# Pipelined quantised attention layer, Mamba layer and expert-gated multi-head attention

A Trainium2 kernel in raw Bass, and a series of changes to it. Each change is traced through the code, then its result is given.

Each call of `turn` runs up to four works on different jobs at once: `prep`, `heads`, `post`, and either `front` or `mamba`. `nc.Fori` loops repeat the full turns. Inside a turn every engine walks `STEPS` steps in its own queue: the PE fills PSUM banks with scores, turned probabilities, projections and numbered pieces, `scalar` takes banks out and does the exponentials, and `vector` does maxima, copies, normalisation and scans. For unit u, `scores(u)` and `softmax(u)` stand in step u, the `probT` copy in step u + 2 and `attend(u)` in step u + 3. Counting semaphores such as `score`, `prob`, `turned`, `attended`, `extra_full` and `extra_free` order the engines, and `link` makes an engine wait for its own instruction.

## The inputs

The reference program's inputs, by name, type and shape:

~~~text
L0_attn_x: float32 [8, 512, 128]
L0_attn_W: float32 [256, 128]
L0_ffn_weight: float32 [128, 128]
L0_ffn_bias: float32 [128]
L1_attn_W_in: float32 [128, 512]
L1_attn_conv_w: float32 [256, 1, 4]
L1_attn_conv_b: float32 [256]
L1_attn_W_x: float32 [256, 96]
L1_attn_W_dt: float32 [64, 256]
L1_attn_b_dt: float32 [256]
L1_attn_A_log: float32 [256, 16]
L1_attn_D_param: float32 [256]
L1_attn_W_out: float32 [256, 128]
L1_ffn_Wq: float32 [16, 64, 128]
L1_ffn_Wk: float32 [16, 64, 128]
L1_ffn_Wv: float32 [8, 64, 128]
L1_ffn_Ws: float32 [16, 8, 128]
L1_ffn_Wd: float32 [16, 8, 128]
L1_ffn_Wo: float32 [8, 128, 64]
~~~

## The kernel

This version passes the check below. Parts that the changes do not touch are left out, as marked.

~~~python
from contextlib import ExitStack
import concourse.bass as bass
from concourse import mybir
F32 = mybir.dt.float32
F32R = mybir.dt.float32r
U32 = mybir.dt.uint32
ALU = mybir.AluOpType
ACT = mybir.ActivationFunctionType
X = mybir.AxisListType.X
P = 128
LN_EPS = 1e-5
NEG = -3.0e38
QBLOCK = 32
FP6_MAX = 7.5
ROUND = 1.5 * 2.0 ** 20
DT_MIN, DT_MAX = 0.001, 0.1
def macaron_kernel(nc, x, L0_W, L0_w, L0_b, W_in, conv_w, conv_b, W_x, W_dt, b_dt, A_log, D_par,
                   W_out, Wq, Wk, Wv, Ws, Wd, Wo, out):
    B, S, D = x.shape
    J = S // P
    H, DH, _ = Wq.shape
    E = Wv.shape[0]
    DI = conv_w.shape[0]
    HALVES = DI // P
    NS = A_log.shape[1]
    RANK = W_dt.shape[0]
    XD = W_x.shape[1]
    CONV = conv_w.shape[2]
    NQ = D // QBLOCK
    JOBS = 2 * B + 3
    TV = P // E
    TO = P // H
    GV = S // TV
    GO = S // TO
    ctx = ExitStack()
    with ctx:
        def sb(name, shape, dt=F32, at=ctx):
            return at.enter_context(nc.sbuf_tensor(name, shape, dt))
        sems = {}
        def sem(name):
            if name not in sems:
                sems[name] = ctx.enter_context(nc.semaphore(name))
            return sems[name]
        ps = ctx.enter_context(nc.psum_tensor("ps", [P, 8, 512], F32))
# ... lines 45 to 49 left out
        v_d = nc.dram_tensor("v_d", (JOBS, S, H * DH), F32).ap()
        x_in = nc.dram_tensor("x_in", (JOBS, S, D), F32).ap()
        x_res = nc.dram_tensor("x_res", (JOBS, S, D), F32).ap()
        pv_d = nc.dram_tensor("pv_d", (S, E * DH), F32).ap()
        mix_d = nc.dram_tensor("mix_d", (S, E * H), F32).ap()
        at_d = nc.dram_tensor("at_d", (JOBS, S, H * DH), F32).ap()
        mo_d = nc.dram_tensor("mo_d", (JOBS, S, H * E), F32).ap()
# ... lines 57 to 84 left out
            def link(ins):
                n[0] += 1
                ins.then_inc(s, 1)
                eng.wait_ge(s, n[0])
# ... lines 89 to 113 left out
        QUANT_PARTS = 15
# ... lines 115 to 118 left out
            def wide(a):
                return a.rearrange("p (n a) -> p n a", a=1).broadcast_to([P, n, QBLOCK])
# ... lines 121 to 268 left out
        NCV, NCO = 8, 8
        VG, OG = GV // NCV, GO // NCO
        UNITS = H * J
        STEPS = UNITS + 6
        NB = 3
        QH = H // 4
        QW = QH * DH
        TOP_PARTS = 7
        UN = NS * HALVES
        NSC, NDC = 5, 3
        PIECES = {
            "post": [(4 + 2 * c, "omix", c) for c in range(NCO)] + [(21, "out", 0)],
            "prep": [(8, "norm", 0), (12, "gate", 0), (14, "gate", 1)] + [(22 + 2 * j, "value", j) for j in range(J)]
            + [(38 + 3 * c, "vmix", c) for c in range(NCV)],
            "front": [(19, "f_z", 0), (21, "f_lin", 0), (27, "f_norm", 0), (29, "f_key", 0), (30, "f_val", 0)]
            + [(32 + j, "f_score", j) for j in range(J)] + [((39, 40, 42, 43)[j], "f_turn", j) for j in range(J)]
            + [(45, "f_att", 0), (60, "f_z", 1), (62, "f_lin", 1)],
            "mamba": [(5, "m_norm", 0)] + [((6, 7, 9, 10)[c], "m_xz", c) for c in range(2 * HALVES)]
            + [(13, "m_dbl", 0)] + [(15 + 2 * c, "m_dt", c) for c in range(HALVES)] + [(UNITS, "m_out", 0)],
        }
        STEP_OF = {(what, c): step for pieces in PIECES.values() for step, what, c in pieces}
        NORM_AT, M_NORM_AT = 4, 1
        TOP_AT = (STEP_OF["gate", 1] + 2, 32)
        MIX_AT = TOP_AT[0] + 2 * TOP_PARTS
        CONV_AT, Z_AT, SILU_AT, DT_AT = 8, 13, 11, 19
        SCAN_AT = [22 + v * 38 // UN for v in range(UN)]
        PROJECT_AT = {h: J * h - 5 if h >= 2 else 0 for h in range(1, H + 1)}
        F_NORM_AT = (1, 24, 48)
        F_QUANT_AT = [[4 + i for i in range(QUANT_PARTS)], [51 + i // 2 for i in range(QUANT_PARTS)]]
        dbl_d = nc.dram_tensor("dbl_d", (2 * NS, S), F32).ap()
        with ExitStack() as ph:
            def t(name, shape, dt=F32):
                return sb("h_" + name, shape, dt, at=ph)
            x_prep = t("x_prep", [P, J, D])
            x_post = t("x_post", [P, J, D])
            nT = t("nT", [P, S])
            nT_next = t("nT_next", [P, 2, S], F32R)
            nT_now = t("nT_now", [P, 2, S], F32R)
            gates = t("gates", [P, 2, J, H * E])
            g_top = t("g_top", [P, J * H])
# ... lines 309 to 324 left out
            qT = t("qT", [P, 2, 2, S], F32R)
            prob = t("prob", [P, NB, S])
            probT = t("probT", [P, NB, S])
            nmax = t("nmax", [P, H, J])
# ... lines 329 to 331 left out
            TB, VB, PB, EB = 2, 4, 5, 6
            fb, mb = {}, {}
            def front_buffers(at):
                for name, shape in (("x", [P, J, D]), ("nrm", [P, J, D]), ("stats", [P, J, 6]), ("mv", [P, J, 2]),
                                    ("var_e", [P, J]), ("rstd", [P, J]), ("z", [P, J * NQ, QBLOCK]),
                                    ("p2", [P, J * NQ, QBLOCK]), ("mg", [P, J * NQ, QBLOCK]),
                                    ("t", [P, J * NQ, QBLOCK]), ("sc", [P, J * NQ]), ("rs", [P, J * NQ]),
                                    ("srcT", [P, S]), ("keyT", [P, S]), ("val", [P, J, D]), ("prob", [P, J, S]),
                                    ("probT", [P, J, S]), ("nmax", [P, J]), ("den", [P, J]), ("rden", [P, J])):
                    fb[name] = sb("f_" + name, shape, at=at)
# ... lines 342 to 346 left out
                                    ("stats", [P, J, 6]), ("mv", [P, J, 2]), ("var_e", [P, J]), ("rstd", [P, J])):
                    mb[name] = sb("m_" + name, shape, at=at)
            def rows(a, s):
                return a[bass.ds(s, 1)].rearrange("a (j p) c -> p (a j) c", p=P)
            def turn(heads=None, prep=None, post=None, front=None, mamba=None, last=False):
                works = {"heads": heads, "prep": prep, "post": post, "front": front, "mamba": mamba}
                works = {name for name, s in works.items() if s is not None}
                projected = [h for h in range(1, H + 1) if ("prep" if h == H else "heads") in works]
                order = sorted(p for name in works & set(PIECES) for p in PIECES[name])
                assert all(a[0] < b[0] for a, b in zip(order, order[2:]))
                num = {(what, c): k + 1 for k, (_, what, c) in enumerate(order)}
                def by_act(v):
                    return "mamba" in works and (v % 2 == 1 or SCAN_AT[0] - 4 <= v < SCAN_AT[-1])
                def wait_probT(pe, v):
                    mine = [w for w in range(v + 1) if by_act(w) == by_act(v)]
                    pe.wait_ge(sem("probT_act" if by_act(v) else "probT_dve"), len(mine))
                def by_pool(v):
                    return v % 4 != 0
                def wait_drive(eng, v):
                    mine = [w for w in range(v + 1) if by_pool(w) == by_pool(v)]
                    eng.wait_ge(sem("drive_pool" if by_pool(v) else "drive_dve"), len(mine))
                def drive(eng, v):
                    n, h = divmod(v, HALVES)
                    if n == 0:
                        eng.wait_ge(sem("dtx"), 1)
                    eng.wait_ge(sem(f"b_in{n % 2}"), 16 * (n // 2 + 1))
                    if v >= NSC and v - NSC < HALVES:
                        eng.wait_ge(sem("read"), v - NSC + 1)
                    elif v >= NSC:
                        eng.wait_ge(sem("summed"), v - NSC - HALVES + 1)
                    eng.tensor_tensor(mb["scan"][:, v % NSC, :], mb["xpad"][:, h, CONV - 1:],
                                      mb["b_rows"][:, n % 2, :], ALU.mult).then_inc(sem("drive_pool" if by_pool(v) else "drive_dve"), 1)
                with nc.Block() as block:
                    @block.sync
                    def _(sp):
                        def v_load(q):
                            if q >= 2:
                                sp.wait_ge(sem("attended"), J * QH * (q - 1))
                            sp.dma_start(v_sb[:, q % 2, :, :], rows(v_d, heads)[:, :, q * QW:(q + 1) * QW]
                                         ).then_inc(sem(f"v_in{q}"), 16)
                        def att_store(q):
                            sp.wait_ge(sem("att"), QH * (q + 1))
                            sp.dma_start(rows(at_d, heads)[:, :, q * QW:(q + 1) * QW], att[:, q % 2, :, :]
                                         ).then_inc(sem(f"att_out{q % 2}"), 16)
                        def att2_load(c):
# ... lines 392 to 397 left out
                        def pv_store(j):
                            sp.wait_ge(sem("extra_free"), num["value", j])
                            sp.dma_start(pv_d[j * P:(j + 1) * P, :], pv[:, j % 2, :]).then_inc(sem(f"pv_out{j % 2}"), 16)
# ... lines 401 to 418 left out
                        def c_load(n):
                            if n >= 2:
                                sp.wait_ge(sem("read"), HALVES * (n - 1))
                            sp.dma_start(mb["c_rows"][:, n % 2, :], dbl_d[NS + n:NS + n + 1, :].broadcast_to([P, S])
                                         ).then_inc(sem(f"c_in{n % 2}"), 16)
                        if "prep" in works:
                            sp.dma_start(x_prep[:, :, :], rows(x_in, prep)).then_inc(sem("x_prep_in"), 16)
                        if "mamba" in works:
                            sp.dma_start(mb["x"][:, :, :], rows(x_res, mamba - B)).then_inc(sem("x_mamba_in"), 16)
                        if "front" in works:
                            sp.dma_start(fb["x"][:, :, :], rows(x, front - 1)).then_inc(sem("x_front_in"), 16)
                        for u in range(STEPS):
                            if "heads" in works:
                                for q in range(4):
                                    if u == (0, 0, J * QH + 4, 2 * J * QH + 4)[q]:
# ... lines 434 to 436 left out
                            if "post" in works:
# ... lines 438 to 445 left out
                                if u == STEP_OF["out", 0] + 3:
                                    sp.wait_ge(sem("x_post"), 1)
                                    sp.dma_start(out[B - 1:B].rearrange("a (j p) c -> p (a j) c", p=P) if last
                                                 else rows(x_res, post), x_post[:, :, :]).then_inc(sem("x_out"), 16)
                            if "mamba" in works:
                                if u == STEP_OF["m_dbl", 0] + 2:
                                    sp.wait_ge(sem("extra_free"), num["m_dbl", 0])
# ... lines 453 to 481 left out
                        if "mamba" in works:
                            sp.wait_ge(sem("x_mamba"), 1)
                            sp.dma_start(rows(x_in, mamba), mb["x"][:, :, :]).then_inc(sem("x_out"), 16)
                        if "front" in works:
                            sp.wait_ge(sem("x_front"), 1)
                            sp.dma_start(rows(x_in, front), fb["x"][:, :, :]).then_inc(sem("x_out"), 16)
                        n_x = len(works & {"post", "mamba", "front"}) + last
                        if n_x:
# ... lines 490 to 498 left out
                    def _(pool):
# ... lines 500 to 521 left out
                        def add(v):
                            h = v % HALVES
                            if v > HALVES:
                                pool.wait_ge(sem("summed"), v - HALVES - 1)
                            pool.wait_ge(sem("read"), v + 1)
                            pool.tensor_tensor(mb["y"][:, h, :], mb["y"][:, h, :], mb["scan"][:, v % NSC, :],
                                               ALU.add).then_inc(sem("summed"), 1)
# ... lines 529 to 557 left out
                    def _(pe):
# ... lines 559 to 562 left out
                        def project(h):
# ... lines 564 to 566 left out
                            if h == H:
                                pe.wait_ge(sem("nT_split"), 1)
                            elif n == 0:
                                pe.wait_ge(sem("nT_now"), 1)
                            three_passes(ps[:, PB, :], lambda i: A_split[:, i, h % H, :],
                                         nT_next if h == H else nT_now).then_inc(sem("projected"), 1)
                        def scores(u):
                            h, j = divmod(u, J)
                            if u == 0:
                                pe.wait_ge(sem("nT_now"), 1)
                            if j == 0 and h >= 1:
                                pe.wait_ge(sem("q_lo"), h)
                            if u >= 2:
                                pe.wait_ge(sem("prob"), u - 1)
                            three_passes(ps[:, u % 2, :], lambda i: qT[:, h % 2, i, j * P:(j + 1) * P],
                                         nT_now).then_inc(sem("score"), 1)
                        def turn_probs(u):
                            pe.wait_ge(sem("prob"), u + 1)
                            if u >= 2:
                                wait_probT(pe, u - 2)
# ... lines 587 to 696 left out
                        for u in range(STEPS):
                            if "heads" in works:
                                if 2 <= u < UNITS + 2:
                                    turn_probs(u - 2)
                                if u < UNITS:
                                    scores(u)
                            for h in projected:
                                if u == PROJECT_AT[h]:
                                    project(h)
                            if "heads" in works and 3 <= u < UNITS + 3:
                                attend(u - 3)
                            for k, (step, what, c) in enumerate(order):
                                if step == u:
                                    piece(k, what, c)
                    @block.scalar
                    def _(act):
                        def take_q(h):
                            act.wait_ge(sem("projected"), projected.index(h) + 1)
                            if h >= 2 and "heads" in works:
                                act.wait_ge(sem("score"), J * (h - 1))
                            act.activation(qT[:, h % 2, 0, :], ps[:, PB, :], ACT.Copy).then_inc(sem("q_hi"), 1)
                        def softmax(u):
                            h, j = divmod(u, J)
                            act.wait_ge(sem("row_max"), u + 1)
                            if u >= NB:
                                act.wait_ge(sem("turned"), u - NB + 1)
                            act.activation(prob[:, u % NB, :], ps[:, u % 2, :], ACT.Exp, bias=nmax[:, h, j:j + 1],
                                           accum_out=den[:, h, j:j + 1]).then_inc(sem("prob"), 1)
                        def decay_of(v):
                            n, h = divmod(v, HALVES)
# ... lines 727 to 730 left out
                            act.activation(mb["decay"][:, v % NDC, :], mb["th"][:, h, :], ACT.Exp,
                                           scale=A_neg[:, h, n:n + 1]).then_inc(sem("decay"), 1)
                        def take(k, what, c):
                            act.wait_ge(sem("extra_full"), k + 1)
                            bank = ps[:, EB + k % 2, :]
                            if what == "out":
                                ins = act.activation(out_half[:, :, :].rearrange("p j c -> p (j c)"), bank, ACT.Copy, scale=0.5)
                            elif what == "norm":
                                ins = act.activation(nT[:, :], bank, ACT.Copy)
                            elif what == "gate":
                                act.activation(gates[:, :, 2 * c:2 * c + 2, :],
                                               bank.rearrange("p (j a c) -> p a j c", j=2, a=2), ACT.Copy)
                                ins = act.activation(g_sig[:, 2 * c:2 * c + 2, :],
                                                     bank.rearrange("p (j a c) -> p j a c", j=2, a=2)[:, :, 0, :],
                                                     ACT.Tanh, scale=0.5)
                            elif what == "value":
                                if c >= 2:
                                    act.wait_ge(sem(f"pv_out{c % 2}"), 16 * (c // 2))
                                ins = act.activation(pv[:, c % 2, :], bank, ACT.Copy)
                            elif what == "vmix":
                                if c >= 2:
                                    act.wait_ge(sem(f"v_out{c % 2}"), 16 * (c // 2))
                                ins = act.activation(v_mixed[:, c % 2, :, :].rearrange("p g d -> p (g d)"), bank, ACT.Copy)
                            elif what == "omix":
                                view = bank.rearrange("p (g e t) -> p e g t", g=OG, t=TO)
                                for o in range(2):
                                    to = aT[o * DH:(o + 1) * DH, :, c * OG * TO:(c + 1) * OG * TO]
                                    ins = act.activation(to.rearrange("p e (g t) -> p e g t", t=TO),
                                                         view[o * DH:(o + 1) * DH, o:E:2, :, :], ACT.Copy)
                            elif what == "m_norm":
                                ins = act.activation(mb["nT"][:, :], bank, ACT.Copy)
                            elif what == "m_xz" and c < HALVES:
                                ins = act.activation(mb["xpad"][:, c, CONV - 1:], bank, ACT.Copy)
                            elif what == "m_xz":
                                act.activation(mb["zs"][:, c - HALVES, :], bank, ACT.Copy)
                                ins = act.activation(mb["y"][:, c - HALVES, :], bank, ACT.Tanh, scale=0.5)
                            elif what == "m_dbl":
                                ins = act.activation(mb["x_dbl"][:, :], bank[0:XD, :], ACT.Copy)
                            elif what == "m_dt":
                                act.wait_ge(sem("conv_silu"), 1)
                                ins = act.activation(mb["th"][:, c, :], bank, ACT.Tanh, bias=b_dt_h[:, c:c + 1], scale=0.5)
                            elif what in ("f_z", "f_norm"):
                                ins = act.activation(fb["srcT"][:, :], bank, ACT.Copy)
                            elif what == "f_lin":
                                ins = act.activation(fb["t"][:, :, :].rearrange("p n b -> p (n b)"), bank, ACT.Copy, scale=0.5)
                            elif what == "f_att":
                                ins = act.activation(fb["t"][:, :, :].rearrange("p n b -> p (n b)"), bank, ACT.Copy)
                            elif what == "f_key":
                                ins = act.activation(fb["keyT"][:, :], bank, ACT.Copy)
                            elif what == "f_val":
                                ins = act.activation(fb["val"][:, :, :].rearrange("p j c -> p (j c)"), bank, ACT.Copy)
                            elif what in ("f_score", "f_turn"):
                                w = (c + 1) * P
                                ins = act.activation(fb["prob" if what == "f_score" else "probT"][:, c, 0:w], bank[:, 0:w],
                                                     ACT.Copy)
                            else:
                                assert what == "m_out"
                                ins = act.activation(mb["nrm"][:, :, :].rearrange("p j c -> p (j c)"), bank, ACT.Copy)
                            ins.then_inc(sem("extra_free"), 1)
                        for u in range(STEPS):
                            if "heads" in works:
                                if 2 <= u < UNITS + 2 and by_act(u - 2):
                                    act.wait_ge(sem("turned"), u - 1)
                                    if u - 2 >= NB:
                                        act.wait_ge(sem("attended"), u - 1 - NB)
                                    act.activation(probT[:, (u - 2) % NB, :], ps[:, TB + u % 2, :], ACT.Copy
                                                   ).then_inc(sem("probT_act"), 1)
                                if u < UNITS:
                                    softmax(u)
                            for h in projected:
                                if u == PROJECT_AT[h] + 1:
                                    take_q(h)
                            for k, (step, what, c) in enumerate(order):
                                if step + 1 == u:
                                    take(k, what, c)
                            if "front" in works:
                                for j in range(J):
                                    if u == STEP_OF["f_score", j] + 4:
                                        w = (j + 1) * P
                                        act.wait_ge(sem("f_row_max"), j + 1)
                                        act.activation(fb["prob"][:, j, 0:w], fb["prob"][:, j, 0:w], ACT.Exp,
                                                       bias=fb["nmax"][:, j:j + 1],
                                                       accum_out=fb["den"][:, j:j + 1]).then_inc(sem("f_prob"), 1)
                            if "mamba" in works:
                                if u == SILU_AT - 1:
                                    act.wait_ge(sem("conv"), 1)
                                    act.activation(mb["th"][:, :, :], mb["conv"][:, :, :], ACT.Tanh,
                                                   scale=0.5).then_inc(sem("conv_tanh"), 1)
                                for v in range(UN):
                                    if u == SCAN_AT[v] - 1:
                                        decay_of(v)
                    @block.vector
                    def _(dve):
                        link = links(dve, "dve_chain")
                        def row_max(u):
                            h, j = divmod(u, J)
                            dve.wait_ge(sem("score"), u + 1)
                            dve.tensor_reduce(nmax[:, h, j:j + 1], ps[:, u % 2, :], X, ALU.max,
                                              negate=True).then_inc(sem("row_max"), 1)
                        def head_done(h):
                            q = h // QH
                            link(dve.reciprocal(rden[:, h, :], den[:, h, :]))
                            if h % QH == 0 and q >= 2:
                                dve.wait_ge(sem(f"att_out{q % 2}"), 16)
                            dve.wait_ge(sem("attended"), J * (h + 1))
                            dve.tensor_tensor(
                                att[:, q % 2, :, h % QH * DH:(h % QH + 1) * DH],
                                ps[:, VB, :].rearrange("p (j d) -> p j d", j=J)[:, :, h % 2 * DH:(h % 2 + 1) * DH],
                                rden[:, h, :].rearrange("p (j a) -> p j a", a=1).broadcast_to([P, J, DH]),
                                ALU.mult).then_inc(sem("att"), 1)
                        def top2(a, n):
                            r, i = divmod(n, TOP_PARTS)
                            JH = J * H
                            g = (gates[:, a] if r == 0 else g_rest)[:, :, :].rearrange("p j (h e) -> p (j h) e", e=E)
                            top = g_top[:, :].rearrange("p (n a) -> p n a", a=1).broadcast_to([P, JH, E])
                            fk = first_key[:, :].rearrange("p (a e) -> p a e", a=1).broadcast_to([P, JH, E])
                            key = g_key[:, :, :]
                            pick = chosen[:, a, :, :].rearrange("p j (h e) -> p (j h) e", e=E)
                            if i == 0:
                                link(dve.tensor_reduce(g_top[:, :], g, X, ALU.max))
                            elif i == 1:
                                link(dve.tensor_tensor(key, g, top, ALU.is_equal))
                            elif i == 2:
                                link(dve.tensor_tensor(key, key, fk, ALU.mult))
                            elif i == 3:
                                link(dve.tensor_reduce(g_top[:, :], key, X, ALU.max))
                            elif i == 4:
                                link(dve.tensor_tensor(key, key, top, ALU.is_equal))
                            elif i == 5 and r == 0:
                                link(dve.tensor_copy(pick, key))
                            elif i == 5:
                                dve.tensor_tensor(pick, pick, key, ALU.add).then_inc(sem("chosen"), 1)
                                dve.wait_ge(sem("chosen"), a + 1)
                            else:
                                link(dve.scalar_tensor_tensor(
                                    out=g_rest[:, :, :].rearrange("p j c -> p (j c)"),
                                    in0=key.rearrange("p n e -> p (n e)"), scalar=NEG,
                                    in1=gates[:, a, :, :].rearrange("p j c -> p (j c)"), op0=ALU.mult, op1=ALU.add))
                        def mix_gates():
                            link(dve.tensor_scalar(g_sig[:, :, :], g_sig[:, :, :], 0.5, 0.5, ALU.mult, ALU.add))
                            for j in range(J):
                                ins = dve.tensor_tensor(mix[:, j, :, :].rearrange("p e h -> p h e"),
                                                        g_sig[:, j, :].rearrange("p (h e) -> p h e", e=E),
                                                        chosen[:, 0, j, :].rearrange("p (h e) -> p h e", e=E), ALU.mult)
                            ins.then_inc(sem("mix"), 1)
                        def front_step(u):
                            x_, z, t_ = fb["x"], fb["z"], fb["t"][:, :, :].rearrange("p n b -> p (n b)")
                            flat = x_[:, :, :].rearrange("p j c -> p (j c)")
                            if u == F_NORM_AT[0]:
                                dve.wait_ge(sem("x_front_in"), 16)
                            for k in range(3):
                                if F_NORM_AT[k] <= u < F_NORM_AT[k] + 3:
                                    layer_norm(dve, link, x_, k, "f_ln", fb, part=u - F_NORM_AT[k],
                                               done=sem("f_normed") if k == 1 else None)
                            for k in range(2):
                                for i in range(QUANT_PARTS):
                                    if u == F_QUANT_AT[k][i]:
                                        quantise_part(dve, link, fb["nrm"][:, :, :].rearrange(
                                            "p j (n b) -> p (j n) b", b=QBLOCK), fb, i, sem("quantised"))
                                if u == STEP_OF["f_z", k]:
                                    link(dve.tensor_tensor(
                                        x_[:, :, :], x_[:, :, :],
                                        half_b[:, :].rearrange("p (a c) -> p a c", a=1).broadcast_to([P, J, D]), ALU.add))
                                if u == STEP_OF["f_lin", k] + 2:
                                    dve.wait_ge(sem("extra_free"), num["f_lin", k])
                                    ins = dve.tensor_tensor(flat, flat, t_, ALU.add)
                                    if k == 0:
                                        link(ins)
                                    else:
                                        ins.then_inc(sem("x_front"), 1)
                            if u == STEP_OF["f_norm", 0]:
                                dve.wait_ge(sem("f_normed"), 1)
                                link(dve.tensor_tensor(x_[:, :, :], x_[:, :, :], fb["nrm"][:, :, :], ALU.add))
                            for j in range(J):
                                w = (j + 1) * P
                                if u == STEP_OF["f_score", j] + 2:
                                    dve.wait_ge(sem("extra_free"), num["f_score", j])
                                    link(dve.tensor_tensor(fb["prob"][:, j, w - P:w], fb["prob"][:, j, w - P:w],
                                                           causal[:, :], ALU.add))
                                if u == STEP_OF["f_score", j] + 3:
                                    dve.tensor_reduce(fb["nmax"][:, j:j + 1], fb["prob"][:, j, 0:w], X, ALU.max,
                                                      negate=True).then_inc(sem("f_row_max"), 1)
                            if u == STEP_OF["f_turn", J - 1]:
                                dve.wait_ge(sem("f_prob"), J)
                                link(dve.reciprocal(fb["rden"][:, :], fb["den"][:, :]))
                            if u == STEP_OF["f_att", 0] + 2:
                                dve.wait_ge(sem("extra_free"), num["f_att", 0])
                                for j in range(J):
                                    ins = dve.scalar_tensor_tensor(out=x_[:, j, :], in0=t_[:, j * D:(j + 1) * D],
                                                                   scalar=fb["rden"][:, j:j + 1], in1=x_[:, j, :],
                                                                   op0=ALU.mult, op1=ALU.add)
                                link(ins)
# ... lines 923 to 946 left out
                        def scan(v):
                            dve.wait_ge(sem("decay"), v + 1)
                            wait_drive(dve, v)
                            place = mb["scan"][:, v % NSC, :]
                            dve.tensor_tensor_scan(place, mb["decay"][:, v % NDC, :], place, 0.0,
                                                   ALU.mult, ALU.add).then_inc(sem("state"), 1)
                        def read(v):
                            n, h = divmod(v, HALVES)
                            dve.wait_ge(sem(f"c_in{n % 2}"), 16 * (n // 2 + 1))
                            dve.wait_ge(sem("state"), v + 1)
                            place = mb["scan"][:, v % NSC, :]
                            dve.tensor_tensor(mb["y"][:, h, :] if n == 0 else place, place, mb["c_rows"][:, n % 2, :],
                                              ALU.mult).then_inc(sem("read"), 1)
                        def gate_y():
                            dve.wait_ge(sem("summed"), UN - HALVES)
                            for h in range(HALVES):
                                ins = dve.scalar_tensor_tensor(out=mb["y"][:, h, :], in0=mb["conv"][:, h, :],
                                                               scalar=D_sb[:, h:h + 1], in1=mb["y"][:, h, :],
                                                               op0=ALU.mult, op1=ALU.add)
                            link(ins)
                            dve.tensor_tensor(mb["y"][:, :, :], mb["y"][:, :, :], mb["zs"][:, :, :],
                                              ALU.mult).then_inc(sem("y_gated"), 1)
                        if "heads" in works:
                            dve.tensor_copy(nT_now[:, :, :], nT_next[:, :, :]).then_inc(sem("nT_now"), 1)
                        for u in range(STEPS):
                            if "heads" in works:
                                if u >= 4 and (u - 4) % J == J - 1 and (u - 4) // J < H:
                                    head_done((u - 4) // J)
                                if 2 <= u < UNITS + 2 and not by_act(u - 2):
                                    dve.wait_ge(sem("turned"), u - 1)
                                    if u - 2 >= NB:
                                        dve.wait_ge(sem("attended"), u - 1 - NB)
                                    dve.tensor_copy(probT[:, (u - 2) % NB, :], ps[:, TB + u % 2, :]
                                                    ).then_inc(sem("probT_dve"), 1)
                                if u < UNITS:
                                    row_max(u)
                            for h in projected:
                                if u == PROJECT_AT[h] + 2:
                                    dve.wait_ge(sem("q_hi"), projected.index(h) + 1)
                                    dve.tensor_tensor(qT[:, h % 2, 1, :], ps[:, PB, :], qT[:, h % 2, 0, :].bitcast(F32),
                                                      ALU.subtract).then_inc(sem("q_lo"), 1)
                            if "prep" in works:
                                if u == STEP_OF["norm", 0] + 2:
                                    dve.wait_ge(sem("extra_free"), num["norm", 0])
                                    if "heads" in works:
                                        dve.wait_ge(sem("nT_now"), 1)
                                    link(dve.tensor_copy(nT_next[:, 0, :], nT[:, :]))
                                    dve.tensor_tensor(nT_next[:, 1, :], nT[:, :], nT_next[:, 0, :].bitcast(F32),
                                                      ALU.subtract).then_inc(sem("nT_split"), 1)
                                if u == NORM_AT:
                                    dve.wait_ge(sem("x_prep_in"), 16)
                                if NORM_AT <= u < NORM_AT + 3:
                                    layer_norm(dve, link, x_prep, 0, "ln", ln, part=u - NORM_AT, done=sem("normed"))
                                if u == TOP_AT[0]:
                                    dve.wait_ge(sem("extra_free"), num["gate", 1])
                                for a in range(2):
                                    if TOP_AT[a] <= u < TOP_AT[a] + 2 * TOP_PARTS - 1:
                                        top2(a, u - TOP_AT[a])
                                if u == MIX_AT:
                                    mix_gates()
                            if "post" in works and u == STEP_OF["out", 0] + 2:
                                dve.wait_ge(sem("extra_free"), num["out", 0])
                                dve.wait_ge(sem("x_post_in"), 16)
                                dve.tensor_tensor(x_post[:, :, :], x_post[:, :, :], out_half[:, :, :],
                                                  ALU.add).then_inc(sem("x_post"), 1)
                            if "front" in works:
                                front_step(u)
                            if "mamba" in works:
                                if u == M_NORM_AT:
                                    dve.wait_ge(sem("x_mamba_in"), 16)
                                if M_NORM_AT <= u < M_NORM_AT + 3:
                                    layer_norm(dve, link, mb["x"], 0, "m_ln", mb, part=u - M_NORM_AT,
                                               done=sem("m_normed"))
                                if u == CONV_AT:
                                    dve.wait_ge(sem("pad"), 1)
                                    dve.wait_ge(sem("extra_free"), num["m_xz", HALVES - 1])
                                for k in range(CONV):
                                    if u == CONV_AT + k // 2:
                                        conv_tap(k)
                                if u == Z_AT:
                                    dve.wait_ge(sem("extra_free"), num["m_xz", 2 * HALVES - 1])
                                    silu(mb["zs"][:, :, :], mb["y"][:, :, :], "z_silu")
                                if u == SILU_AT:
                                    dve.wait_ge(sem("conv_tanh"), 1)
                                    silu(mb["conv"][:, :, :], mb["th"][:, :, :], "conv_silu")
                                if u == DT_AT:
                                    step_size()
                                if u == DT_AT + 1:
                                    dve.wait_ge(sem("dt"), 1)
                                    dve.tensor_tensor(mb["xpad"][:, :, CONV - 1:], mb["th"][:, :, :], mb["conv"][:, :, :],
                                                      ALU.mult).then_inc(sem("dtx"), 1)
                                for v in range(UN):
                                    if u == SCAN_AT[v] + 1:
                                        read(v)
                                for v in range(UN):
                                    if u == SCAN_AT[v] - 1 and not by_pool(v):
                                        drive(dve, v)
                                for v in range(UN):
                                    if u == SCAN_AT[v]:
                                        scan(v)
                                if u == SCAN_AT[-1] + 3:
                                    gate_y()
                                if u == STEP_OF["m_out", 0] + 2:
                                    dve.wait_ge(sem("extra_free"), num["m_out", 0])
                                    dve.tensor_tensor(mb["x"][:, :, :], mb["x"][:, :, :], mb["nrm"][:, :, :],
                                                      ALU.add).then_inc(sem("x_mamba"), 1)
                zero_semaphores()
            with ExitStack() as f_scope:
                front_buffers(f_scope)
                turn(front=1)
                turn(front=2, prep=1)
                with nc.Fori(1, B - 1) as job:
                    turn(heads=job, prep=job + 1, post=job - 1, front=job + 2)
            with ExitStack() as m_scope:
                mamba_buffers(m_scope)
                with nc.Fori(B - 1, 2 * B + 1) as job:
                    turn(heads=job, prep=job + 1, post=job - 1, mamba=job + 2)
            turn(post=2 * B, last=True)
_INS = ['L0_attn_x', 'L0_attn_W', 'L0_ffn_weight', 'L0_ffn_bias', 'L1_attn_W_in', 'L1_attn_conv_w',
        'L1_attn_conv_b', 'L1_attn_W_x', 'L1_attn_W_dt', 'L1_attn_b_dt', 'L1_attn_A_log', 'L1_attn_D_param',
        'L1_attn_W_out', 'L1_ffn_Wq', 'L1_ffn_Wk', 'L1_ffn_Wv', 'L1_ffn_Ws', 'L1_ffn_Wd', 'L1_ffn_Wo']
def kernel(**inputs):
# ... lines 1069 to 1074 left out
    for name in _INS:
        a = _np.ascontiguousarray(inputs[name])
        arrays[f"in_{name}_dram"] = a
        args.append(nc.dram_tensor(f"in_{name}_dram", a.shape, _mybir.dt.from_np(a.dtype), kind="ExternalInput").ap())
    shape = inputs['L0_attn_x'].shape
    args.append(nc.dram_tensor("out_0_dram", shape, _mybir.dt.float32, kind="ExternalOutput").ap())
    macaron_kernel(nc, *args)
    r = _run(nc, [arrays], core_ids=[0])
    return r.results[0]["out_0_dram"]
~~~

## The check

Each version is built for the chip and then run in the instruction-level simulator with its race detector on. The run must end, and the outputs must be finite and agree with the reference within bounds. A version can fail by a data race (a PSUM bank conflict among them), a semaphore race, a deadlock, NaN or inf, wrong values, a read of memory that it has not written, or a refusal by the build. The simulator fills memory that was never written with NaN and refuses most reads of bytes that still belong to an earlier tile.

## Change 1, to the kernel above

~~~diff
--- before.py
+++ after.py
@@ -988,11 +988,14 @@
                             if "prep" in works:
                                 if u == STEP_OF["norm", 0] + 2:
                                     dve.wait_ge(sem("extra_free"), num["norm", 0])
-                                    if "heads" in works:
-                                        dve.wait_ge(sem("nT_now"), 1)
                                     link(dve.tensor_copy(nT_next[:, 0, :], nT[:, :]))
                                     dve.tensor_tensor(nT_next[:, 1, :], nT[:, :], nT_next[:, 0, :].bitcast(F32),
                                                       ALU.subtract).then_inc(sem("nT_split"), 1)
+                                if u == UNITS + 2:
+                                    if "heads" in works:
+                                        dve.wait_ge(sem("score"), UNITS)
+                                    dve.wait_ge(sem("nT_split"), 1)
+                                    link(dve.tensor_copy(nT_now[:, :, :], nT_next[:, :, :]))
                                 if u == NORM_AT:
                                     dve.wait_ge(sem("x_prep_in"), 16)
                                 if NORM_AT <= u < NORM_AT + 3:
~~~

The change drops the `nT_now` wait before `vector` splits `nT` into `nT_next`, and adds a copy of `nT_next` into `nT_now` at step `UNITS + 2` of turns with `prep`. Two things are to be checked: whether the copy opening the turn has finished reading `nT_next` before the split overwrites it, and whether every read of `nT_now` by `scores` and `project` has finished before the added copy.

In turns with `heads`, `vector` opens with `dve.tensor_copy(nT_now[:, :, :], nT_next[:, :, :]).then_inc(sem("nT_now"), 1)`. The split comes at step 10, since `norm` stands at 8. By then `row_max(0)` has waited for `score` 1, and `scores(0)` on the PE first executes `pe.wait_ge(sem("nT_now"), 1)`. The opening copy's completion therefore lies behind a wait `vector` has already made. Turns without `heads` issue no opening copy.

`scores` raises `score` once per unit, UNITS in all. S fills a 512-column bank, so J is 4, and the last `project` reading `nT_now`, h = H - 1, stands at step UNITS - 9, ahead of `scores(UNITS - 1)`; `project(H)` reads `nT_next`. The Trainium skill's TensorE page states that matmuls complete in program order, so `score` at UNITS closes every read.

Neither new wait can stick: `row_max(UNITS - 1)` already awaited that count, and `vector` raised `nT_split` at step 10. `link` completes the added copy, and the next opening copy rewrites `nT_now` from the same `nT_next`.

Verdict: it passes the check.

Result: the version passed the check.

## Change 2, to the kernel above

This one passes the check and is taken as given; later changes start from it.

~~~diff
--- before.py
+++ after.py
@@ -356,7 +356,7 @@
                 assert all(a[0] < b[0] for a, b in zip(order, order[2:]))
                 num = {(what, c): k + 1 for k, (_, what, c) in enumerate(order)}
                 def by_act(v):
-                    return "mamba" in works and (v % 2 == 1 or SCAN_AT[0] - 4 <= v < SCAN_AT[-1])
+                    return v % 4 == 3 or "mamba" in works and (v % 2 == 1 or SCAN_AT[0] - 4 <= v < SCAN_AT[-1])
                 def wait_probT(pe, v):
                     mine = [w for w in range(v + 1) if by_act(w) == by_act(v)]
                     pe.wait_ge(sem("probT_act" if by_act(v) else "probT_dve"), len(mine))
@@ -788,6 +788,9 @@
                                 ins = act.activation(mb["nrm"][:, :, :].rearrange("p j c -> p (j c)"), bank, ACT.Copy)
                             ins.then_inc(sem("extra_free"), 1)
                         for u in range(STEPS):
+                            for k, (step, what, c) in enumerate(order):
+                                if step + 1 == u:
+                                    take(k, what, c)
                             if "heads" in works:
                                 if 2 <= u < UNITS + 2 and by_act(u - 2):
                                     act.wait_ge(sem("turned"), u - 1)
@@ -800,9 +803,6 @@
                             for h in projected:
                                 if u == PROJECT_AT[h] + 1:
                                     take_q(h)
-                            for k, (step, what, c) in enumerate(order):
-                                if step + 1 == u:
-                                    take(k, what, c)
                             if "front" in works:
                                 for j in range(J):
                                     if u == STEP_OF["f_score", j] + 4:
@@ -829,6 +829,7 @@
                                               negate=True).then_inc(sem("row_max"), 1)
                         def head_done(h):
                             q = h // QH
+                            dve.wait_ge(sem("prob"), J * (h + 1))
                             link(dve.reciprocal(rden[:, h, :], den[:, h, :]))
                             if h % QH == 0 and q >= 2:
                                 dve.wait_ge(sem(f"att_out{q % 2}"), 16)
@@ -970,8 +971,6 @@
                             dve.tensor_copy(nT_now[:, :, :], nT_next[:, :, :]).then_inc(sem("nT_now"), 1)
                         for u in range(STEPS):
                             if "heads" in works:
-                                if u >= 4 and (u - 4) % J == J - 1 and (u - 4) // J < H:
-                                    head_done((u - 4) // J)
                                 if 2 <= u < UNITS + 2 and not by_act(u - 2):
                                     dve.wait_ge(sem("turned"), u - 1)
                                     if u - 2 >= NB:
@@ -1004,13 +1003,19 @@
                                         top2(a, u - TOP_AT[a])
                                 if u == MIX_AT:
                                     mix_gates()
+                            if "front" in works:
+                                front_step(u)
+                            if "mamba" in works:
+                                for v in range(UN):
+                                    if u == SCAN_AT[v] + 1:
+                                        read(v)
+                            if "heads" in works and u >= 3 and (u - 3) % J == J - 1 and (u - 3) // J < H:
+                                head_done((u - 3) // J)
                             if "post" in works and u == STEP_OF["out", 0] + 2:
                                 dve.wait_ge(sem("extra_free"), num["out", 0])
                                 dve.wait_ge(sem("x_post_in"), 16)
                                 dve.tensor_tensor(x_post[:, :, :], x_post[:, :, :], out_half[:, :, :],
                                                   ALU.add).then_inc(sem("x_post"), 1)
-                            if "front" in works:
-                                front_step(u)
                             if "mamba" in works:
                                 if u == M_NORM_AT:
                                     dve.wait_ge(sem("x_mamba_in"), 16)
@@ -1035,9 +1040,6 @@
                                     dve.wait_ge(sem("dt"), 1)
                                     dve.tensor_tensor(mb["xpad"][:, :, CONV - 1:], mb["th"][:, :, :], mb["conv"][:, :, :],
                                                       ALU.mult).then_inc(sem("dtx"), 1)
-                                for v in range(UN):
-                                    if u == SCAN_AT[v] + 1:
-                                        read(v)
                                 for v in range(UN):
                                     if u == SCAN_AT[v] - 1 and not by_pool(v):
                                         drive(dve, v)
~~~

## Change 3, on top of change 2

~~~diff
--- before.py
+++ after.py
@@ -971,6 +971,8 @@
                             dve.tensor_copy(nT_now[:, :, :], nT_next[:, :, :]).then_inc(sem("nT_now"), 1)
                         for u in range(STEPS):
                             if "heads" in works:
+                                if u >= 4 and (u - 4) % J == J - 1 and (u - 4) // J < H:
+                                    head_done((u - 4) // J)
                                 if 2 <= u < UNITS + 2 and not by_act(u - 2):
                                     dve.wait_ge(sem("turned"), u - 1)
                                     if u - 2 >= NB:
~~~

The change adds a call of `head_done` at the top of the `vector` step, under a `u - 4` condition, and keeps the existing call under `u - 3`. Two things are to be checked: whether `att` reaching `QH * (q + 1)` in `att_store` still means that all heads of quarter `q` are written, and whether each write of `att[:, q % 2]` is ordered against the store reading it.

At step 6 the test `u - 3` gives 3, so `head_done(0)` runs; at step 7 the test `u - 4` gives 3, so it runs again. Each head thus raises `att` twice, and `QH * (q + 1)` is reached when only half the heads are written. `att_store` could then read columns of its quarter that are still missing, which would hurt a chip too.

The second multiply also rewrites columns of `att[:, q % 2]` that are already counted, and a store may be reading them. Both faults need `att` at QH. `f_lin` at 62 is used at step 64 < UNITS + 6, so H is at least 15 and QH at least 3.

An earlier fault lies in `rden`. In the first turn with `heads`, nothing on `vector` stands between the calls. The first call's multiply reads `rden[:, 0, :]` and signals only `att`, which `vector` never awaits. The second call awaits `prob` 4, raised by `scalar`, and its `reciprocal` writes `rden[:, 0, :]` with the read not known finished. That is a race, although the rewritten quotients are equal.

Verdict: it fails with a data race.

Result: the version failed with a data race.

~~~text
RaceCondition: Single-core race (core 0)
WRITE(h_rden) without proper synchronization with prior op READ(h_rden) which is DVE instruction #300, but this WRITE is only synchronized with DVE instructions through #299.
Prior Instruction I-3488 : DVE TensorTensor wait:S[attended]>=4 out=[dt.float32@h_att_set:[[2048, 128], [256, 4], [1, 64]]] in=[dt.float32@ps_set+2048:[[4096, 128], [128, 4], [1, 64]], dt.float32@h_rden_set:[[64, 128], [1, 4], [0, 64]]] op=AluOpType.mult  update:S[att]++1
Current Instruction I-3490 : DVE Reciprocal wait:S[prob]>=4 out=[dt.float32@h_rden_set:[[64, 128], [1, 4]]] in=[dt.float32@h_den_set:[[64, 128], [1, 4]]]  update:S[dve_chain]++1
~~~

## Change 4, on top of change 2

~~~diff
--- before.py
+++ after.py
@@ -356,7 +356,7 @@
                 assert all(a[0] < b[0] for a, b in zip(order, order[2:]))
                 num = {(what, c): k + 1 for k, (_, what, c) in enumerate(order)}
                 def by_act(v):
-                    return v % 4 == 3 or "mamba" in works and (v % 2 == 1 or SCAN_AT[0] - 4 <= v < SCAN_AT[-1])
+                    return "mamba" in works and (v % 2 == 1 or SCAN_AT[0] - 4 <= v < SCAN_AT[-1])
                 def wait_probT(pe, v):
                     mine = [w for w in range(v + 1) if by_act(w) == by_act(v)]
                     pe.wait_ge(sem("probT_act" if by_act(v) else "probT_dve"), len(mine))
~~~

The change drops the `v % 4 == 3` clause from `by_act`, so that `scalar` makes `probT` copies only in turns with `mamba`. Two things are to be checked: whether the counts in `wait_probT` match the increments of `probT_act` and `probT_dve` in every turn, and whether `vector` can reach each `probT` copy without waiting, in `head_done` or elsewhere, on PE work that needs that copy.

Both step loops and `wait_probT` call the same `by_act`. For `2 <= u < UNITS + 2`, `scalar` issues copy u - 2 when it is true and `vector` when it is false, with one increment per copy. Without `mamba` it is false for every unit, so `vector` makes all UNITS copies and `wait_probT(pe, v)` awaits `probT_dve` v + 1. With `mamba`, `len(mine)` counts the units up to v of v's own class, which its engine copies in rising order. The counts match.

Copy v stands in step v + 2 and awaits `turned` v + 1 and, from v = 3, `attended` v - 2. `turn_probs(v)` needs `softmax(v)` and copy v - 2, and the attended units end at v - 3, copied in step v - 1. `row_max(u)` awaits `scores(u)`, which needs `prob` u - 1. `head_done` at step u = J*(h+1) + 2 awaits unit u - 3, copied in step u - 1; copy u - 2 also stands ahead of it, in step u. `front_step` awaits pieces from step u - 2, behind `attend(u - 5)`, as do the waits for `norm`, `gate` and `out`. Each of `vector`'s copies that these waits rest on is earlier in its queue.

Verdict: it passes the check.

Result: the version passed the check.
